# A change to a kernel

A Trainium2 kernel in raw Bass. Each change is traced through the code before it is run; then its result is given, and at the end why.

## The inputs

From the reference program:

~~~python
kernel_name = 'mk_seq_preln_d4_jaxref_r8_04e8bd'
~~~

The reference program's inputs, by name, type and shape:

~~~text
L0_attn_x: float32 [16, 256, 128]
L0_attn_Wq: float32 [128, 1024]
L0_attn_Wk: float32 [128, 1024]
L0_attn_Wv: float32 [128, 1024]
L0_attn_Wo: float32 [1024, 128]
L0_attn_W_feat: float32 [64, 128]
L0_ffn_W1: float32 [512, 128]
L0_ffn_W2: float32 [128, 512]
L0_ffn_ln_g: float32 [128]
L0_ffn_ln_b: float32 [128]
L0_ffn_router_W: float32 [64, 128]
L0_ffn_router_b: float32 [64]
L0_ffn_raw_U: float32 [64, 128]
L0_ffn_raw_V: float32 [64, 128]
L0_ffn_gamma: float32 [1, 1, 128]
L1_attn_w_q: float32 [128, 1024]
L1_attn_w_kv: float32 [128, 2048]
L1_attn_w_out: float32 [1024, 128]
L1_attn_b_out: float32 [128]
L1_attn_scale: float32 [1, 16, 1, 1]
L1_ffn_kernel: float32 [128, 128]
L1_ffn_bias: float32 [128]
L1_ffn_a: float32 [128, 16]
L1_ffn_b: float32 [16, 128]
L2_attn_Win: float32 [128, 512]
L2_attn_bin: float32 [512]
L2_attn_Wx: float32 [256, 40]
L2_attn_bx: float32 [40]
L2_attn_Wdt: float32 [8, 256]
L2_attn_bdt: float32 [256]
L2_attn_A_log: float32 [256, 16]
L2_attn_Dp: float32 [256]
L2_attn_Wout: float32 [256, 128]
L2_attn_bout: float32 [128]
L2_ffn_Wg: float32 [128, 8]
L2_ffn_bg: float32 [8]
L2_ffn_W1: float32 [8, 128, 512]
L2_ffn_b1: float32 [8, 512]
L2_ffn_W2: float32 [8, 512, 128]
L2_ffn_b2: float32 [8, 128]
L2_ffn_gamma: float32 [128]
L2_ffn_beta: float32 [128]
L3_attn_Wq: float32 [128, 128]
L3_attn_Wk: float32 [128, 128]
L3_attn_Wv: float32 [128, 128]
L3_attn_Wo: float32 [128, 128]
L3_attn_delta: float32 [128]
L3_attn_G1: float32 [128, 64]
L3_attn_G2: float32 [64, 128]
L3_attn_norm_w: float32 [128]
L3_ffn_Wqkv: float32 [6, 128, 3072]
L3_ffn_q_scale: float32 [6, 64]
L3_ffn_k_scale: float32 [6, 64]
L3_ffn_Wo: float32 [6, 1024, 128]
L3_ffn_ln_g: float32 [6, 128]
L3_ffn_ln_b: float32 [6, 128]
L3_ffn_W1: float32 [6, 128, 682]
L3_ffn_b1: float32 [6, 682]
L3_ffn_W2: float32 [6, 341, 128]
L3_ffn_b2: float32 [6, 128]
~~~

## The kernel

This version passes the check below. Parts that the changes do not touch are left out, as marked.

~~~python
from contextlib import ExitStack
import numpy as np
import concourse.bass as bass
from concourse import mybir
ALU = mybir.AluOpType
ACT = mybir.ActivationFunctionType
AX_X = mybir.AxisListType.X
F32 = mybir.dt.float32
U32 = mybir.dt.uint32
BF16 = mybir.dt.bfloat16
P = 128
BATCH, SEQ, D = 16, 256, 128
TILES = BATCH * SEQ // P
GT = 4
GN = GT * P
GROUPS = TILES // GT
GB = GN // SEQ
ST = SEQ // P
H, HD = 16, 64
PAIRS = H // 2
# ... lines 21 to 23 left out
DEPTH, WINDOW = 6, 32
MLP = D * 4 * 2 // 3
MLP_CHUNKS = [(lo, min(P, MLP - lo)) for lo in range(0, MLP, P)]
EXP_LN = "natural_log_exp_and_others"
KEYS0, CAUSAL = SEQ, SEQ + P
def signals(nc, ctx, names):
    return [ctx.enter_context(nc.semaphore(n)) for n in names.split()]
def restart(nc, sems):
    numbers = sorted(s.num for s in sems)
    starts = [n for n in numbers if n - 1 not in numbers]
    ends = [n + 1 for n in numbers if n + 1 not in numbers]
    for a, b in zip(starts, ends):
# ... lines 36 to 41 stand in the diff
        self.ident, self.bank = consts["ident"], bank
        self.stats, self.moments = sb("ln_stats_t", [P, GT, 6]), sb("ln_moments_t", [P, GT, 2])
        self.var, self.log, self.rstd = sb("ln_var_t", [P, GT]), sb("ln_log_t", [P, GT]), sb("ln_rstd_t", [P, GT])
        self.xn, self.xnT = room or (sb("ln_xn", [P, GT, D]), sb("ln_xnT", [P, GN]))
        self.sems = signals(nc, ctx, "ln_stats ln_moments ln_var ln_log ln_rstd ln_normed ln_turned ln_ready".replace("ln_", name + "_"))
# ... lines 47 to 52 stand in the diff
        for t in range(GT):
# ... lines 54 to 71 stand in the diff
            pe.transpose(self.bank[:, t * P:(t + 1) * P], self.xn[:, t, :], self.ident).then_inc(self.turned, 1)
def favor_attention(nc, x, banks, consts, w):
    EPS = 1e-6 * NF
    with ExitStack() as ctx:
        sb = lambda n, s: ctx.enter_context(nc.sbuf_tensor("favor_" + n, s, F32))
        ln = LayerNorm(nc, ctx, consts, banks[:, 7, :], "favor_ln")
        qs, ks = sb("qs", [P, 2, GN]), sb("ks", [P, 2, GN])
        qf, kf = sb("qf", [P, 2, GN]), sb("kf", [P, 2, GN])
        scores = sb("scores", [P, 2, GB, CAUSAL])
        v1 = sb("v1", [P, GT, H, HD + 1])
        den, rden = sb("den", [P, 2, GT]), sb("rden", [P, 2, GT])
        y, yT = sb("y", [P, 2, GT, D]), sb("yT", [P, PAIRS, GN])
        sems = signals(nc, ctx, "projected squared copied featured exped scored masked summed den_ready "
                                "rden_ready head_done v_projected v_copied y_turned y_copied out_ready added")
        (projected, squared, copied, featured, exped, scored, masked, summed, den_ready, rden_ready, head_done,
         v_projected, v_copied, y_turned, y_copied, out_ready, added) = sems
        sems = ln.sems + sems
        with nc.Block() as block:
            @block.sync
            def _(sp):
                sp.wait_ge(w["loaded"], w["total"])
# ... lines 93 to 98 left out
        with nc.Fori(0, GROUPS) as g:
            xg = x[:, bass.ds(g * GT, GT), :]
            with nc.Block() as block:
                @block.tensor
                def _(pe):
                    ln.tensor(pe)
                    pe.wait_ge(ln.ready, 1)
# ... lines 106 to 126 left out
                    def score(h):
# ... lines 128 to 130 left out
                        for b in range(GB):
# ... lines 132 to 136 left out
                            pe.matmul(banks[:, 4 + b, SEQ:CAUSAL], kf[:, h % 2, c + P:c + SEQ],
                                      qf[:, h % 2, c + P:c + SEQ], start=True, stop=True).then_inc(scored, 1)
# ... lines 139 to 205 left out
                def _(dve):
                    ln.vector(dve, xg)
                    def copy(h):
                        for n, s in enumerate((qs, ks)):
                            dve.wait_ge(projected, 2 * h + n + 1)
                            if h >= 2:
                                dve.wait_ge(featured, 2 * (h - 2) + n + 1)
                            dve.tensor_copy(s[0:HD, h % 2, :], banks[0:HD, n, :]).then_inc(copied, 1)
# ... lines 214 to 218 left out
                            dve.tensor_tensor(scores[:, h % 2, b, :], banks[:, 4 + b, 0:CAUSAL], consts["causal"],
                                              ALU.mult).then_inc(masked, 1)
                    def normalize(h):
                        dve.wait_ge(summed, h + 1)
                        out = banks[:, 6, 0:GT * (HD + 1)].rearrange("p (t e) -> p t e", e=HD + 1)
                        dve.tensor_scalar(den[:, h % 2, :], out[:, :, HD], EPS, None, ALU.add).then_inc(den_ready, 1)
                        dve.wait_ge(den_ready, h + 1)
                        dve.reciprocal(rden[:, h % 2, :], den[:, h % 2, :]).then_inc(rden_ready, 1)
                        dve.wait_ge(rden_ready, h + 1)
                        if h >= 4:
                            dve.wait_ge(y_turned, h // 2 - 1)
                        dve.tensor_tensor(y[:, h // 2 % 2, :, h % 2 * HD:(h % 2 + 1) * HD], out[:, :, 0:HD],
                                          spread(rden[:, h % 2, :], HD), ALU.mult)\
                            .then_inc(head_done, 1)
# ... lines 233 to 243 left out
def router_ffn(nc, x, banks, consts, w):
    DFF, NB, TOP, TAU, EPS = 512, 64, 8, 10.0, 1e-6
    CH = DFF // P
    with ExitStack() as ctx:
        sb = lambda n, s: ctx.enter_context(nc.sbuf_tensor("router_" + n, s, F32))
        ln = LayerNorm(nc, ctx, consts, banks[:, 2, :], "router_ln")
        ln2 = LayerNorm(nc, ctx, consts, banks[:, 3, :], "router_ln2")
        unT, vg = sb("unT", [P, NB]), sb("vg", [NB, D])
        rows, sq, ss, root = sb("unit_rows", [NB, 2, D]), sb("unit_sq", [NB, 2, D]), sb("unit_ss", [NB, 2]), sb("unit_root", [NB, 2])
# ... lines 253 to 256 left out
        steps, turned, read = signals(nc, ctx, "unit_steps unit_turned unit_read")
        sems = signals(nc, ctx, "widened gelu_done logits clipped exped alpha_ready top_ready left_ready phi_ready "
                                "total_ready tanh_ready eps_added coef_part coef_ready latent picked_part picked_ready "
                                "picked_turned picked_copied out_ready added")
# ... lines 261 to 263 left out
        sems = ln.sems + ln2.sems + [steps, turned, read] + sems
# ... lines 265 to 296 left out
        with nc.Fori(0, GROUPS) as g:
            xg = x[:, bass.ds(g * GT, GT), :]
# ... lines 299 to 387 left out
def cosine_attention(nc, x, banks, consts, w):
    HALF = INNER // 2
    UP = 2.0 ** 32
    with ExitStack() as ctx:
        sb = lambda n, s: ctx.enter_context(nc.sbuf_tensor("cosine_" + n, s, F32))
        ln = LayerNorm(nc, ctx, consts, banks[:, 7, :], "cosine_ln")
# ... lines 394 to 402 left out
        yT = lambda j: raw[:, 0, :, j * P:(j + 1) * P]
        sems = signals(nc, ctx, "projected squared copied reduced clamped logged rooted scaled unit_v unit_g qk_turned "
                                "qk_copied scored exped summed rden_ready head_done v_copied y_turned y_copied "
                                "out_ready added peak_ready npeak_ready")
# ... lines 407 to 409 left out
        sems = ln.sems + sems
# ... lines 411 to 427 left out
        with nc.Fori(0, GROUPS) as g:
            xg = x[:, bass.ds(g * GT, GT), :]
            with nc.Block() as block:
                @block.tensor
                def _(pe):
# ... lines 433 to 457 left out
                    def score(h):
# ... lines 459 to 463 left out
                        lo = HD * (h % 2)
# ... lines 465 to 508 left out
                def _(act):
# ... lines 510 to 532 left out
                    def exp(h):
                        for b in range(GB):
# ... lines 535 to 537 left out
                            act.activation(probs[:, h % 2, b, :], banks[:, 2 * (h % 2) + b, :], ACT.Exp,
                                           bias=npeak[:, h:h + 1], scale=peak[:, h:h + 1]).then_inc(exped, 1)
# ... lines 540 to 552 left out
                def _(dve):
# ... lines 554 to 590 left out
                    dve.tensor_tensor(xg, xg, banks[:, 4, :].rearrange("p (t d) -> p t d", d=D), ALU.add)\
                        .then_inc(added, 1)
            restart(nc, sems)
def int4_linear(nc, x, banks, consts, w):
    RANK, QMAX = 16, 7.0
    ROUND = 1.5 * 2.0 ** 23
    with ExitStack() as ctx:
        sb = lambda n, s: ctx.enter_context(nc.sbuf_tensor("int4_" + n, s, F32))
        ln = LayerNorm(nc, ctx, consts, banks[:, 2, :], "int4_ln")
        rowmax, allmax, step, rstep = sb("rowmax", [P, 1]), sb("allmax", [P, 1]), sb("step", [P, 1]), sb("rstep", [P, 1])
        wq, low = sb("wq", [P, D]), sb("low", [RANK, GN])
        quant, quant_max = signals(nc, ctx, "quant_steps quant_max")
        sems = signals(nc, ctx, "low_ready low_copied out_ready added")
        low_ready, low_copied, out_ready, added = sems
        sems = ln.sems + [quant, quant_max] + sems
        with nc.Block() as block:
            @block.sync
            def _(sp):
                sp.wait_ge(w["loaded"], w["total"])
        with nc.Block() as block:
            @block.vector
            def _(dve):
                dve.tensor_reduce(rowmax[:], w["kernel"][:], AX_X, ALU.max, apply_absolute_value=True).then_inc(quant, 1)
                dve.wait_ge(quant_max, 1)
                dve.tensor_scalar(step[:], allmax[:], 1.0 / QMAX, None, ALU.mult).then_inc(quant, 1)
                dve.wait_ge(quant, 2)
                dve.reciprocal(rstep[:], step[:]).then_inc(quant, 1)
# ... lines 618 to 626 left out
                dve.tensor_scalar(wq[:], wq[:], step[:], None, ALU.mult).then_inc(quant, 1)
            @block.gpsimd
            def _(pool):
                pool.wait_ge(quant, 1)
                pool.partition_all_reduce(allmax[:], rowmax[:], P, bass.bass_isa.ReduceOp.max).then_inc(quant_max, 1)
# ... lines 632 to 635 left out
        with nc.Fori(0, GROUPS) as g:
            xg = x[:, bass.ds(g * GT, GT), :]
            with nc.Block() as block:
                @block.tensor
                def _(pe):
                    ln.tensor(pe)
                    pe.wait_ge(ln.ready, 1)
                    pe.matmul(banks[0:RANK, 0, :], w["a"][:], ln.xnT[:], start=True, stop=True).then_inc(low_ready, 1)
# ... lines 644 to 649 left out
                    last.then_inc(out_ready, 1)
                @block.scalar
                def _(act):
                    ln.scalar(act)
                    act.wait_ge(low_ready, 1)
                    act.copy(low[:], banks[0:RANK, 0, :]).then_inc(low_copied, 1)
                @block.vector
                def _(dve):
                    ln.vector(dve, xg)
                    dve.wait_ge(out_ready, 1)
                    dve.tensor_tensor(xg, xg, banks[:, 1, :].rearrange("p (t d) -> p t d", d=D), ALU.add)\
                        .then_inc(added, 1)
            restart(nc, sems)
def state_space(nc, x, banks, consts, w):
    INNER_D, NS, RANK = 256, 16, 8
# ... lines 665 to 694 stand in the diff
                act.preload_act_table_set(EXP_LN)
                act.activation(a_neg[:], w["A_log"][:], ACT.Exp).then_inc(prep, 1)
            @block.vector
# ... lines 698 to 848 stand in the diff
    with ExitStack() as ctx:
        sb = lambda n, s, d=F32: ctx.enter_context(nc.sbuf_tensor("experts_" + n, s, d))
        ln = LayerNorm(nc, ctx, consts, banks[:, 7, :], "experts_ln")
        ln2 = LayerNorm(nc, ctx, consts, banks[:, 7, :], "experts_ln2")
        hT = sb("hT", [P, 2, CH, GN])
        peak, z, mass, rmass, prob = sb("peak", [P, GT]), sb("z", [P, GT, E]), sb("mass", [P, GT]), sb("rmass", [P, GT]), sb("prob", [P, GT, E])
        top, place, placef = sb("top", [P, GT, 8]), sb("place", [P, GT, 8], U32), sb("placef", [P, GT, 8])
        pair, rpair, share = sb("pair", [P, GT]), sb("rpair", [P, GT]), sb("share", [P, GT, TOP])
        part, weight, weightT = sb("part", [P, TOP, GT, E]), sb("weight", [P, GT, E]), sb("weightT", [E, GN])
        acc = sb("acc", [P, GT, D])
        sems = signals(nc, ctx, "logits peak_ready centred exped mass_ready rmass_ready prob_ready top_ready placed "
                                "place_copied pair_sum pair_eps rpair_ready share_ready parted weighted w_turned "
                                "w_copied bias_ready acc_ready widened gelu_done narrowed taken scaled_out shifted added")
        (logits, peak_ready, centred, exped, mass_ready, rmass_ready, prob_ready, top_ready, placed, place_copied,
         pair_sum, pair_eps, rpair_ready, share_ready, parted, weighted, w_turned, w_copied, bias_ready, acc_ready,
         widened, gelu_done, narrowed, taken, scaled_out, shifted, added) = sems
        sems = ln.sems + ln2.sems + sems
        with nc.Block() as block:
            @block.sync
            def _(sp):
                sp.wait_ge(w["loaded"], w["total"])
        with nc.Fori(0, GROUPS) as g:
            xg = x[:, bass.ds(g * GT, GT), :]
            with nc.Block() as block:
                @block.tensor
                def _(pe):
                    ln.tensor(pe)
                    pe.wait_ge(ln.ready, 1)
# ... lines 877 to 881 left out
                    def widen(e):
                        for c in range(CH):
# ... lines 884 to 886 left out
                            pe.matmul(banks[:, n % 2, :], w["W1"][:, e, c * P:(c + 1) * P], ln.xnT[:], start=True,
                                      stop=True).then_inc(widened, 1)
# ... lines 889 to 914 left out
                def _(act):
# ... lines 916 to 918 left out
                    act.activation(z[:], z[:], ACT.Exp).then_inc(exped, 1)
                    for n in range(E * CH):
                        e, c = n // CH, n % CH
                        act.wait_ge(widened, n + 1)
# ... lines 923 to 929 left out
                def _(dve):
                    ln.vector(dve, xg)
                    dve.wait_ge(logits, 1)
                    lo = banks[:, 2, 0:GT * E].rearrange("p (t e) -> p t e", e=E)
# ... lines 934 to 961 left out
                            dve.tensor_scalar(part[:, r, t, :], consts["count"], placef[:, t, r:r + 1],
                                              share[:, t, r:r + 1], ALU.is_equal, ALU.mult).then_inc(parted, 1)
# ... lines 964 to 989 left out
def gated_recurrence(nc, x, banks, consts, w):
    HEADS, HW, CHUNK, EPS = 2, 64, 64, 1e-5
    NC = GN // CHUNK
    SC = NC // GB
    with ExitStack() as ctx:
        sb = lambda n, s: ctx.enter_context(nc.sbuf_tensor("hgrn_" + n, s, F32))
        ln = LayerNorm(nc, ctx, consts, banks[:, 7, :], "hgrn_ln")
        ndelta = sb("ndelta", [P, 1])
        q, k, z, mag, logf, G = (sb("" + n, [P, GN]) for n in ("q", "k", "z", "mag", "logf", "G"))
# ... lines 999 to 1002 left out
        kv, S = sb("kv", [P, NC, D]), sb("S", [P, NC, D])
        o, osq, ms, lms, rms = sb("o", [CHUNK, NC, D]), sb("osq", [CHUNK, NC, D]), sb("ms", [CHUNK, NC * HEADS]), sb("lms", [CHUNK, NC * HEADS]), sb("rms", [CHUNK, NC * HEADS])
        oT = sb("oT", [P, GN])
        prep = signals(nc, ctx, "prep")[0]
        sems = signals(nc, ctx, "projected q_silu k_sigmoid z_biased low_copied v_ready v_copied gates gate_ready "
                                "mag_ready mag_exp mag_log logf_ready G_ready eG_ready enG_ready q_ready k_ready "
                                "keys_turned keys_copied att_ready att_masked kv_ready kv_scaled S_ready o_ready "
                                "o_gated o_squared ms_ready ms_eps ms_log rms_ready o_normed o_turned oT_ready "
                                "out_ready added")
# ... lines 1012 to 1015 left out
        sems = ln.sems + [prep] + sems
# ... lines 1017 to 1026 left out
                dve.tensor_scalar(ndelta[:], w["delta"][:], -1.0, None, ALU.mult)
        with nc.Fori(0, GROUPS) as g:
            xg = x[:, bass.ds(g * GT, GT), :]
            with nc.Block() as block:
# ... lines 1031 to 1112 left out
                def _(dve):
                    ln.vector(dve, xg)
                    dve.wait_ge(projected, 1)
                    dve.tensor_scalar(z[:], banks[:, 0, :], w["delta"][:], None, ALU.add).then_inc(z_biased, 1)
# ... lines 1117 to 1124 left out
                    dve.tensor_tensor_scan(G[:], consts["inside"], logf[:], 0.0, ALU.mult, ALU.add).then_inc(G_ready, 1)
# ... lines 1126 to 1138 left out
                    into = lambda c: (S[:, c + 1, :] if c % SC == 0 else kv[:, c, :])
# ... lines 1140 to 1170 left out
    last = pe.matmul(half[:, 1::ST, :], consts["carry"], y[:, 0::ST, D // 2:], start=False, stop=True)
# ... lines 1172 to 1177 left out
def local_step(nc, y, banks, consts, w, loaded, tables, tmp, sems, heads_of, make_of, mlp_of, parity,
# ... lines 1179 to 1184 left out
    CH = len(MLP_CHUNKS)
# ... lines 1186 to 1189 left out
     v_copied, o_turned, o_copied, out_ready, added, tabled, peaked) = attention
    (mlp_shifted, mlp_low_half, mlp_high_half, stats_done, moments_done, var_done, log_done, rstd_done, normed,
     ln_turned, ln_ready, gated, gate_taken, gelu_done, widened, hidden, biased, mlp_out_ready, joined) = mlp
# ... lines 1193 to 1197 left out
    ms, xn, xnT = tmp["mlp_ys"], tmp["mlp_xn"], tmp["mlp_xnT"]
    gate = hT = tmp["gate"]
# ... lines 1200 to 1205 left out
    A, B, M = make_of is not None, heads_of is not None, mlp_of is not None
# ... lines 1207 to 1224 left out
        n, rest = divmod(i - first, every)
        if rest == 0 and 0 <= n < units:
            do(n)
    with nc.Block() as block:
# ... lines 1229 to 1344 left out
        def _(act):
# ... lines 1346 to 1402 left out
            def gelu(_):
                full = sum(m == P for _, m in MLP_CHUNKS)
                rest = MLP_CHUNKS[-1][1]
# ... lines 1406 to 1430 left out
        def _(pool):
            if A and new_tables:
                pool.wait_ge(tabled, 3)
            for k in range(QK if A else 0):
# ... lines 1435 to 1438 left out
                for r in range(2):
                    lo, other = slice(32 * r, 32 * r + 32), slice(32 - 32 * r, 64 - 32 * r)
# ... lines 1441 to 1448 left out
        def _(dve):
# ... lines 1450 to 1484 left out
            def normalize(h):
                dve.wait_ge(summed, h + 1)
                out = banks[:, V_BANK, 0:GT * (HD + 1)].rearrange("p (t e) -> p t e", e=HD + 1)
                dve.reciprocal(rden[:, h % 2, :], out[:, :, HD]).then_inc(rden_ready, 1)
                dve.wait_ge(rden_ready, h + 1)
                if h >= 4:
                    dve.wait_ge(o_turned, h // 2 - 1)
                dve.tensor_tensor(o[:, h // 2 % 2, :, h % 2 * HD:(h % 2 + 1) * HD], out[:, :, 0:HD],
                                  spread(rden[:, h % 2, :], HD), ALU.mult).then_inc(head_done, 1)
# ... lines 1494 to 1558 left out
def local_layers(nc, x, banks, consts, t, out):
    f = "L3_ffn_"
    y = x
    with ExitStack() as ctx:
        sb = lambda n, s: ctx.enter_context(nc.sbuf_tensor("local_" + n, s, F32))
# ... lines 1564 to 1581 left out
        with ExitStack() as inner:
# ... lines 1583 to 1603 left out
            with nc.Fori(0, GROUPS) as g:
                xg = x[:, bass.ds(g * GT, GT), :]
# ... lines 1606 to 1615 left out
        def moves(layer):
# ... lines 1617 to 1624 left out
            rest = MLP_CHUNKS[-1][1]
# ... lines 1626 to 1644 left out
        with ExitStack() as inner:
            sems = signals(nc, inner, ATTENTION_SIGNALS), signals(nc, inner, MLP_SIGNALS)
            step = lambda *args, **more: local_step(nc, y, banks, consts, lw, loaded, tables, tmp, sems, *args, **more)
# ... lines 1648 to 1667 left out
        with nc.Block() as block:
            @block.sync
            def _(sp):
                sp.dma_start(back, residual).then_inc(returned, 16)
# ... lines 1672 to 1676 left out
class Weights:
    def __init__(self, nc, ctx, t, stage, prefix):
        self.nc, self.ctx, self.t, self.prefix, self.stage = nc, ctx, t, prefix, stage
        self.moves, self.tiles = [], {"loaded": signals(nc, ctx, stage + "_loaded")[0]}
    def add(self, name, shape, source):
        tile = self.ctx.enter_context(self.nc.sbuf_tensor(f"{self.stage}_w_{name}", shape, F32))
        self.tiles[name] = tile
# ... lines 1684 to 1686 left out
    def load(self, sp):
        for tile, source in self.moves:
            sp.dma_start(tile, source).then_inc(self.tiles["loaded"], 16)
def weights(nc, ctx, t):
    row = lambda a: a.rearrange("(o n) -> o n", o=1)
# ... lines 1692 to 1727 left out
    mamba = Weights(nc, ctx, t, "mamba", f)
    mamba.add("Win", [P, 512], t[f + "Win"])
    mamba.add("bin", [P, 4], t[f + "binT"])
    mamba.add("Wdp", [P, 2, 8], t[f + "Wx"].rearrange("(c p) n -> p c n", p=P)[:, :, 0:8])
    mamba.add("Wbc", [P, 2, 192], t[f + "Wbc"].rearrange("(c p) n -> p c n", p=P))
    mamba.add("bdp", [8, 1], column(t[f + "bx"][0:8]))
    mamba.add("bbc", [96, 2], t[f + "bbc"])
    mamba.add("Wdt", [8, 256], t[f + "Wdt"])
    mamba.add("bdt", [P, 2], t[f + "bdtT"])
    mamba.add("A_log", [P, 2, 16], t[f + "A_log"].rearrange("(c p) n -> p c n", p=P))
# ... lines 1738 to 1743 stand in the diff
    experts.add("bg", [1, 8], row(t[f + "bg"]))
    experts.add("W1", [P, 8, 512], t[f + "W1"].rearrange("e d f -> d e f"))
    experts.add("b1", [P, 32], t[f + "b1T"])
    experts.add("W2", [P, 8, 4, D], t[f + "W2"].rearrange("e (c p) d -> p e c d", p=P))
    experts.add("b2", [8, D], t[f + "b2"])
    experts.add("gamma", [P, D], t[f + "gamma"].partition_broadcast(P))
    experts.add("beta", [P, D], t[f + "beta"].partition_broadcast(P))
    f = "L3_attn_"
    hgrn = Weights(nc, ctx, t, "hgrn", f)
    for n, m in (("Wq", D), ("Wk", D), ("Wv", D), ("G1", 64), ("Wo", D)):
        hgrn.add(n, [P, m], t[f + n])
    hgrn.add("G2", [64, D], t[f + "G2"])
    hgrn.add("delta", [P, 1], column(t[f + "delta"]))
    hgrn.add("norm_w", [P, 1], column(t[f + "norm_w"]))
    return {"favor": favor, "router": router, "cosine": cosine, "int4": int4, "mamba": mamba, "experts": experts,
            "hgrn": hgrn}
RUN = {"favor": favor_attention, "router": router_ffn, "cosine": cosine_attention, "int4": int4_linear,
       "mamba": state_space, "experts": expert_ffn, "hgrn": gated_recurrence}
def build(nc, t, out, stages):
    with ExitStack() as ctx:
        sb = lambda n, s, d=F32: ctx.enter_context(nc.sbuf_tensor(n, s, d))
        banks = ctx.enter_context(nc.psum_tensor("banks", [P, 8, 512], F32))
        x = sb("x", [P, TILES, D])
        consts = {n: sb(n, list(t[n].shape))[:] for n in ("ident", "ones", "next", "carry", "band")}
# ... lines 1768 to 1774 stand in the diff
            def _(sp):
                sp.dma_start(x[:], t["L0_attn_x"].rearrange("b (t p) d -> p (b t) d", p=P)).then_inc(x_loaded, 16)
                for n in consts:
                    sp.dma_start(consts[n], t[n]).then_inc(consts_loaded, 16)
                for w in ws.values():
                    w.load(sp)
                sp.wait_ge(x_loaded, 16)
                sp.wait_ge(consts_loaded, 16 * len(consts))
        for stage in stages:
            if stage != "local":
                RUN[stage](nc, x, banks, consts, ws[stage].tiles)
        with nc.Block() as block:
            @block.sync
            def _(sp):
                for w in ws.values():
                    sp.wait_ge(w.tiles["loaded"], w.tiles["total"])
# ... lines 1791 to 1793 left out
        with nc.Block() as block:
            @block.sync
            def _(sp):
                sp.dma_start(out.rearrange("b (t p) d -> p (b t) d", p=P), x[:]).then_inc(stored, 16)
                sp.wait_ge(stored, 16)
def rotary():
# ... lines 1800 to 1804 left out
    scale = base[None, :].astype(np.float64) ** ((at - SEQ // 2) / (WINDOW // 2))[:, None]
# ... lines 1806 to 1809 left out
def shape_constants():
    i = np.arange(P)
    ahead = np.arange(P + WINDOW)[None, :] - i[:, None]
    seen = np.where((ahead >= 0) & (ahead <= WINDOW), 0.0, -1e30).astype(np.float32)
    band = np.concatenate([seen, seen[:, :P]], 1)
    tri = (i[:, None] <= i[None, :]).astype(np.float32)
    return {"ident": np.eye(P, dtype=np.float32), "causal": np.concatenate([tri, np.ones((P, P), np.float32), tri], 1),
            "ones": np.ones((P, P), np.float32),
            "pick": np.tile(np.repeat(np.eye(32, 16, dtype=np.float32), P, 1), (3, 1)),
            "count": np.tile(np.arange(8, dtype=np.float32), (P, 1)),
            "inside": np.tile((np.arange(GN) % 64 != 0).astype(np.float32), (P, 1)),
# ... lines 1821 to 1847 left out
~~~

## The check

Each version is built for the chip and then run in the instruction-level simulator with its race detector on. The run must end, and the outputs must be finite and agree with the reference within bounds. A version can fail by a data race, a semaphore race, a deadlock, NaN or inf, wrong values, a read of memory that it has not written, or a refusal by the build. The simulator fills memory that was never written with NaN and refuses most reads of bytes that still belong to an earlier tile.

## Change 1, to the kernel above

~~~diff
--- before.py
+++ after.py
@@ -36,6 +36,14 @@
         nc.all_engine_barrier(sems_to_clear=range(a, b))
 def spread(a, n):
     return a.unsqueeze(-1).broadcast_to([*a.shape, n])
+def pipeline(nc, step):
+    step(None, 0, 1)
+    with nc.Fori(0, (GROUPS - 2) // 2) as pair:
+        g = 2 * pair
+        step(g, g + 1, 0)
+        step(g + 1, g + 2, 1)
+    step(GROUPS - 2, GROUPS - 1, 0)
+    step(GROUPS - 1, None, 1)
 class LayerNorm:
     def __init__(self, nc, ctx, consts, bank, name, room=None):
         sb = lambda n, s: ctx.enter_context(nc.sbuf_tensor(n.replace("ln", name, 1), s, F32))
@@ -47,6 +55,9 @@
         (self.stats_done, self.moments_done, self.var_done, self.log_done, self.rstd_done, self.normed,
          self.turned, self.ready) = self.sems
     def vector(self, dve, x):
+        self.gather_moments(dve, x)
+        self.normalize(dve, x)
+    def gather_moments(self, dve, x):
         for t in range(GT):
             dve.bn_stats(self.stats[:, t, :], x[:, t, :]).then_inc(self.stats_done, 1)
         dve.wait_ge(self.stats_done, GT)
@@ -54,18 +65,23 @@
             dve.bn_aggr(self.moments[:, t, :], self.stats[:, t, :]).then_inc(self.moments_done, 1)
         dve.wait_ge(self.moments_done, GT)
         dve.tensor_scalar(self.var[:], self.moments[:, :, 1], LN_EPS, None, ALU.add).then_inc(self.var_done, 1)
+    def normalize(self, dve, x):
         dve.wait_ge(self.rstd_done, 1)
         for t in range(GT):
             dve.tensor_scalar(self.xn[:, t, :], x[:, t, :], self.moments[:, t, 0:1], self.rstd[:, t:t + 1],
                               ALU.subtract, ALU.mult).then_inc(self.normed, 1)
     def scalar(self, act, copy=True):
+        self.root(act)
+        if copy:
+            self.copy(act)
+    def root(self, act):
         act.wait_ge(self.var_done, 1)
         act.activation(self.log[:], self.var[:], ACT.Ln).then_inc(self.log_done, 1)
         act.wait_ge(self.log_done, 1)
         act.activation(self.rstd[:], self.log[:], ACT.Exp, scale=-0.5).then_inc(self.rstd_done, 1)
-        if copy:
-            act.wait_ge(self.turned, GT)
-            act.copy(self.xnT[:], self.bank).then_inc(self.ready, 1)
+    def copy(self, act):
+        act.wait_ge(self.turned, GT)
+        act.copy(self.xnT[:], self.bank).then_inc(self.ready, 1)
     def tensor(self, pe):
         for t in range(GT):
             pe.wait_ge(self.normed, t + 1)
@@ -665,30 +681,33 @@
     SPLIT = 3 * 32
     CH = INNER_D // P
     with ExitStack() as ctx:
-        sb = lambda n, s: ctx.enter_context(nc.sbuf_tensor("mamba_" + n, s, F32))
-        ln = LayerNorm(nc, ctx, consts, banks[:, 7, :], "mamba_ln")
+        sb = lambda n, s, d=F32: ctx.enter_context(nc.sbuf_tensor("mamba_" + n, s, d))
+        ln = LayerNorm(nc, ctx, consts, banks[:, 0, :], "mamba_ln")
         a_neg = sb("a_neg", [P, CH, NS])
-        xs, gate = sb("xs", [P, CH, GN]), sb("gate", [P, CH, GN])
-        dp = sb("dp", [RANK, GN])
+        xs_of, gate_of, delta_of, dx_of = (sb(n, [P, 2, CH, GN]) for n in ("xs", "gate", "delta", "dx"))
         whole = sb("b_and_c", [SPLIT, 2, GN])
-        parts = ctx.enter_context(nc.sbuf_tensor("mamba_parts", [SPLIT, 2, GN], BF16))
-        pick = ctx.enter_context(nc.sbuf_tensor("mamba_pick", [SPLIT, NS * P], BF16))
-        v, mag, delta, dx = (sb(n, [P, CH, GN]) for n in ("dt_in", "dt_mag", "delta", "dx"))
-        decay, drive, state, seen = (sb(n, [P, 2, CH, GN]) for n in ("decay", "drive", "state", "seen"))
+        parts_of = sb("parts", [SPLIT, 2, 2, GN], BF16)
+        pick = sb("pick", [SPLIT, NS * P], BF16)
+        v = sb("dt_in", [P, CH, GN])
+        dp = ln.xn[0:RANK].rearrange("p t d -> p (t d)")
+        decay, drive, state = (sb(n, [P, 2, CH, GN]) for n in ("decay", "drive", "state"))
+        seen = sb("seen", [P, 3, CH, GN])
         c_wide = sb("c_wide", [P, 2, GN])
-        yT = sb("yT", [P, CH, GN])
-        prep = signals(nc, ctx, "prep")[0]
-        sems = signals(nc, ctx, "widened xs_ready gate_ready lowered dp_biased whole_ready high_part rest middle_part low_part dt_ready dt_biased mag_ready mag_exp "
-                                "mag_log delta_ready dx_ready b_spread c_spread c_copied decayed driven scanned "
-                                "read_out gathered skip_added gated out_ready added")
-        (widened, xs_ready, gate_ready, lowered, dp_biased, whole_ready, high_part, rest, middle_part, low_part, dt_ready, dt_biased, mag_ready, mag_exp, mag_log,
-         delta_ready, dx_ready, b_spread, c_spread, c_copied, decayed, driven, scanned, read_out, gathered, skip_added,
-         gated, out_ready, added) = sems
+        rows = drive[0:SPLIT].rearrange("p a c n -> p (a c n)")
+        prep, pick_loaded = signals(nc, ctx, "prep pick_loaded")
+        sems = signals(nc, ctx, "widened xs_ready gate_ready lowered dp_biased whole_ready high_part rest middle_part "
+                                "low_part dt_ready dt_biased mag_ready mag_exp mag_log delta_ready dx_ready b_spread "
+                                "c_spread c_copied decayed driven scanned read_out gathered skip_added gated out_ready added")
+        (widened, xs_ready, gate_ready, lowered, dp_biased, whole_ready, high_part, rest, middle_part, low_part,
+         dt_ready, dt_biased, mag_ready, mag_exp, mag_log, delta_ready, dx_ready, b_spread, c_spread, c_copied, decayed,
+         driven, scanned, read_out, gathered, skip_added, gated, out_ready, added) = sems
         sems = ln.sems + [prep] + sems
         with nc.Block() as block:
             @block.sync
             def _(sp):
                 sp.wait_ge(w["loaded"], w["total"])
+                sp.dma_start(rows, w["pick"]).then_inc(pick_loaded, 16)
+                sp.wait_ge(pick_loaded, 16)
         with nc.Block() as block:
             @block.scalar
             def _(act):
@@ -698,151 +717,203 @@
             def _(dve):
                 dve.wait_ge(prep, 1)
                 dve.tensor_scalar(a_neg[:], a_neg[:], -1.0, None, ALU.mult).then_inc(prep, 1)
-                dve.tensor_copy(pick[:], consts["pick"])
+                dve.tensor_copy(pick[:], rows)
                 for r in range(2):
                     for c in range(CH):
                         for b in range(GB):
                             dve.memset(decay[:, r, c, b * SEQ:b * SEQ + 1], 0.0)
         restart(nc, sems)
-        with nc.Fori(0, GROUPS) as g:
-            xg = x[:, bass.ds(g * GT, GT), :]
+        MEASURE, NORMALIZE, TURN, TURNED, WIDEN, SILU, LOWER, BIAS, LOWER_C, BIAS_C, LAST_DT, SPLIT_ALL, SOFTPLUS, DELTA = \
+            0, 1, 2, 3, 4, 4, 6, 7, 8, 9, 10, 11, 12, 13
+        def step(scan_of, make_of, parity):
+            S, A = scan_of is not None, make_of is not None
+            xg = x[:, bass.ds(scan_of * GT, GT), :] if S else None
+            xa = x[:, bass.ds(make_of * GT, GT), :] if A else None
+            xs, gate, delta, dx = (a[:, parity] for a in (xs_of, gate_of, delta_of, dx_of))
+            xs_new, gate_new, delta_new, dx_new = (a[:, 1 - parity] for a in (xs_of, gate_of, delta_of, dx_of))
+            yT = xs
+            mag = delta_new
+            parts, parts_new = parts_of[:, parity], parts_of[:, 1 - parity]
             with nc.Block() as block:
                 @block.tensor
                 def _(pe):
-                    ln.tensor(pe)
-                    pe.wait_ge(ln.ready, 1)
-                    for c in range(2 * CH):
-                        pe.matmul(banks[:, c, :], w["Win"][:, c * P:(c + 1) * P], ln.xnT[:], start=True, stop=True)\
-                            .then_inc(widened, 1)
-                    pe.wait_ge(xs_ready, CH)
-                    for n, (name, lo, m) in enumerate((("Wdp", 0, RANK), ("Wbc", 0, SPLIT), ("Wbc", SPLIT, SPLIT))):
+                    def lower(n):
+                        name, lo, m = (("Wdp", 0, RANK), ("Wbc", 0, SPLIT), ("Wbc", SPLIT, SPLIT))[n]
                         for c in range(CH):
-                            last = pe.matmul(banks[0:m, 4 + n, :], w[name][:, c, lo:lo + m], xs[:, c, :],
+                            last = pe.matmul(banks[0:m, n % 2, :], w[name][:, c, lo:lo + m], xs_new[:, c, :],
                                              start=(c == 0), stop=(c == CH - 1))
                         last.then_inc(lowered, 1)
-                    pe.wait_ge(dp_biased, 1)
-                    for c in range(CH):
-                        pe.matmul(banks[:, c, :], w["Wdt"][:, c * P:(c + 1) * P], dp[:], start=True, stop=True)\
+                    def dt(c):
+                        pe.matmul(banks[:, 1 - c, :], w["Wdt"][:, c * P:(c + 1) * P], dp, start=True, stop=True)\
                             .then_inc(dt_ready, 1)
-                    pe.wait_ge(low_part, 1)
-                    pe.wait_ge(gate_ready, CH)
+                    def make(n):
+                        if n == TURN:
+                            ln.tensor(pe)
+                        if n == WIDEN:
+                            pe.wait_ge(ln.ready, 1)
+                            for c in range(2 * CH):
+                                if c >= 2:
+                                    pe.wait_ge(xs_ready, c - 1)
+                                pe.matmul(banks[:, c % 2, :], w["Win"][:, c * P:(c + 1) * P], ln.xnT[:], start=True, stop=True)\
+                                    .then_inc(widened, 1)
+                        if n == LOWER:
+                            pe.wait_ge(xs_ready, CH)
+                            pe.wait_ge(gate_ready, CH)
+                            lower(0)
+                            lower(1)
+                        if n == LOWER_C:
+                            pe.wait_ge(dp_biased, 1)
+                            lower(2)
+                            pe.wait_ge(whole_ready, 1)
+                            dt(0)
+                        if n == LAST_DT:
+                            pe.wait_ge(whole_ready, 2)
+                            dt(1)
                     def gather(n):
                         pe.wait_ge(read_out, n + 1)
                         for c in range(CH):
-                            last = pe.matmul(banks[:, 6 + c, :], consts["ident"], seen[:, n % 2, c, :],
+                            last = pe.matmul(banks[:, 6 + c, :], consts["ident"], seen[:, n % 3, c, :],
                                              start=(n == 0), stop=(n == NS - 1))
                         last.then_inc(gathered, 1)
                     for n in range(NS):
-                        row = pick[:, n * P:(n + 1) * P]
-                        if n >= 2:
-                            pe.wait_ge(driven, n - 1)
-                        pe.matmul(banks[:, 2 + n % 2, :], row, parts[:, 0, :], start=True, stop=True).then_inc(b_spread, 1)
-                        if n >= 2:
-                            pe.wait_ge(c_copied, n - 1)
-                        pe.matmul(banks[:, 4 + n % 2, :], row, parts[:, 1, :], start=True, stop=True).then_inc(c_spread, 1)
-                        if n:
-                            gather(n - 1)
-                    gather(NS - 1)
-                    pe.wait_ge(gated, CH)
-                    for t in range(GT):
-                        o = banks[:, 0, t * P:(t + 1) * P]
-                        for c in range(CH):
-                            pe.matmul(o, yT[:, c, t * P:(t + 1) * P], w["Wout"][:, c, :], start=(c == 0), stop=False)
-                        last = pe.matmul(o, consts["ones"][0:1, 0:P], w["bout"][:], start=False, stop=True)
-                    last.then_inc(out_ready, 1)
+                        if S:
+                            row = pick[:, n * P:(n + 1) * P]
+                            if n >= 2:
+                                pe.wait_ge(driven, n - 1)
+                            pe.matmul(banks[:, 2 + n % 2, :], row, parts[:, 0, :], start=True, stop=True).then_inc(b_spread, 1)
+                            if n >= 2:
+                                pe.wait_ge(c_copied, n - 1)
+                            pe.matmul(banks[:, 4 + n % 2, :], row, parts[:, 1, :], start=True, stop=True).then_inc(c_spread, 1)
+                            if n >= 2:
+                                gather(n - 2)
+                        if A:
+                            make(n)
+                    if S:
+                        gather(NS - 2)
+                        gather(NS - 1)
+                        if A:
+                            pe.wait_ge(dt_biased, CH)
+                        pe.wait_ge(gated, CH)
+                        for t in range(GT):
+                            o = banks[:, 0, t * P:(t + 1) * P]
+                            for c in range(CH):
+                                pe.matmul(o, yT[:, c, t * P:(t + 1) * P], w["Wout"][:, c, :], start=(c == 0), stop=False)
+                            last = pe.matmul(o, consts["ones"][0:1, 0:P], w["bout"][:], start=False, stop=True)
+                        last.then_inc(out_ready, 1)
                 @block.scalar
                 def _(act):
-                    act.preload_act_table_set(EXP_LN)
-                    ln.scalar(act)
-                    for c in range(CH):
-                        act.wait_ge(widened, c + 1)
-                        act.activation(xs[:, c, :], banks[:, c, :], ACT.Silu, bias=w["bin"][:, c:c + 1]).then_inc(xs_ready, 1)
-                    for c in range(CH):
-                        act.wait_ge(widened, CH + c + 1)
-                        act.activation(gate[:, c, :], banks[:, CH + c, :], ACT.Silu, bias=w["bin"][:, CH + c:CH + c + 1])\
-                            .then_inc(gate_ready, 1)
-                    act.preload_act_table_set(EXP_LN)
-                    act.wait_ge(dt_biased, CH)
-                    act.activation(mag[:], v[:], ACT.Abs).then_inc(mag_ready, 1)
-                    act.wait_ge(mag_ready, 1)
-                    act.activation(mag[:], mag[:], ACT.Exp, scale=-1.0).then_inc(mag_exp, 1)
-                    act.wait_ge(mag_exp, 1)
-                    act.activation(mag[:], mag[:], ACT.Ln, bias=1.0).then_inc(mag_log, 1)
-                    act.wait_ge(delta_ready, 1)
+                    def make(n):
+                        if n == MEASURE:
+                            ln.root(act)
+                        if n == TURNED:
+                            ln.copy(act)
+                        if n == SILU:
+                            for c in range(2 * CH):
+                                into, ready = (xs_new, xs_ready) if c < CH else (gate_new, gate_ready)
+                                act.wait_ge(widened, c + 1)
+                                act.activation(into[:, c % CH, :], banks[:, c % 2, :], ACT.Silu, bias=w["bin"][:, c:c + 1])\
+                                    .then_inc(ready, 1)
+                            act.preload_act_table_set(EXP_LN)
+                        if n == SOFTPLUS:
+                            act.wait_ge(dt_biased, CH)
+                            act.activation(mag[:], v[:], ACT.Abs).then_inc(mag_ready, 1)
+                            act.wait_ge(mag_ready, 1)
+                            act.activation(mag[:], mag[:], ACT.Exp, scale=-1.0).then_inc(mag_exp, 1)
+                            act.wait_ge(mag_exp, 1)
+                            act.activation(mag[:], mag[:], ACT.Ln, bias=1.0).then_inc(mag_log, 1)
                     for n in range(NS):
-                        if n >= 2:
-                            act.wait_ge(scanned, CH * (n - 1))
-                        for c in range(CH):
-                            into = decay[:, n % 2, c, :].rearrange("p (b s) -> p b s", s=SEQ)[:, :, 1:]
-                            act.activation(into, delta[:, c, :].rearrange("p (b s) -> p b s", s=SEQ)[:, :, 1:], ACT.Exp,
-                                           scale=a_neg[:, c, n:n + 1]).then_inc(decayed, 1)
-                        act.wait_ge(c_spread, n + 1)
-                        if n >= 2:
-                            act.wait_ge(read_out, n - 1)
-                        act.copy(c_wide[:, n % 2, :], banks[:, 4 + n % 2, :]).then_inc(c_copied, 1)
+                        if S:
+                            if n >= 2:
+                                act.wait_ge(scanned, CH * (n - 1))
+                            for c in range(CH):
+                                into = decay[:, n % 2, c, :].rearrange("p (b s) -> p b s", s=SEQ)[:, :, 1:]
+                                act.activation(into, delta[:, c, :].rearrange("p (b s) -> p b s", s=SEQ)[:, :, 1:], ACT.Exp,
+                                               scale=a_neg[:, c, n:n + 1]).then_inc(decayed, 1)
+                            act.wait_ge(c_spread, n + 1)
+                            if n >= 2:
+                                act.wait_ge(read_out, n - 1)
+                            act.copy(c_wide[:, n % 2, :], banks[:, 4 + n % 2, :]).then_inc(c_copied, 1)
+                        if A:
+                            make(n)
                 @block.gpsimd
                 def _(pool):
-                    for n in range(NS):
+                    for n in range(NS if S else 0):
                         pool.wait_ge(scanned, CH * (n + 1))
                         pool.wait_ge(c_copied, n + 1)
-                        if n >= 2:
-                            pool.wait_ge(gathered, n - 1)
-                        pool.tensor_tensor(seen[:, n % 2, :, :], state[:, n % 2, :, :],
+                        if n >= 3:
+                            pool.wait_ge(gathered, n - 2)
+                        pool.tensor_tensor(seen[:, n % 3, :, :], state[:, n % 2, :, :],
                                            c_wide[:, n % 2:n % 2 + 1, :].broadcast_to([P, CH, GN]), ALU.mult)\
                             .then_inc(read_out, 1)
                 @block.vector
                 def _(dve):
-                    ln.vector(dve, xg)
-                    dve.wait_ge(lowered, 1)
-                    dve.tensor_scalar(dp[:], banks[0:RANK, 4, :], w["bdp"][:], None, ALU.add).then_inc(dp_biased, 1)
-                    for n in range(2):
+                    def bias_whole(n):
                         dve.wait_ge(lowered, n + 2)
-                        dve.tensor_scalar(whole[:, n, :], banks[0:SPLIT, 5 + n, :], w["bbc"][:, n:n + 1], None, ALU.add)\
+                        dve.tensor_scalar(whole[:, n, :], banks[0:SPLIT, 1 - n, :], w["bbc"][:, n:n + 1], None, ALU.add)\
                             .then_inc(whole_ready, 1)
-                    for c in range(CH):
+                    def bias_dt(c):
                         dve.wait_ge(dt_ready, c + 1)
-                        dve.tensor_scalar(v[:, c, :], banks[:, c, :], w["bdt"][:, c:c + 1], None, ALU.add).then_inc(dt_biased, 1)
-                    dve.wait_ge(whole_ready, 2)
-                    dve.tensor_copy(parts[:], whole[:]).then_inc(high_part, 1)
-                    for lo, hi in ((32, 64), (64, SPLIT)):
-                        dve.wait_ge(high_part, 1)
-                        dve.tensor_tensor(whole[lo:hi], whole[lo:hi], parts[lo:hi], ALU.subtract).then_inc(rest, 1)
-                    for n, (lo, hi) in enumerate(((32, 64), (64, SPLIT))):
-                        dve.wait_ge(rest, n + 1)
-                        dve.tensor_copy(parts[lo:hi], whole[lo:hi]).then_inc(middle_part, 1)
-                    dve.wait_ge(middle_part, 2)
-                    dve.tensor_tensor(parts[64:SPLIT], whole[64:SPLIT], parts[64:SPLIT], ALU.subtract).then_inc(low_part, 1)
-                    dve.wait_ge(dt_biased, CH)
-                    dve.wait_ge(mag_log, 1)
-                    dve.scalar_tensor_tensor(delta[:], v[:], 0.0, mag[:], ALU.max, ALU.add).then_inc(delta_ready, 1)
-                    dve.wait_ge(delta_ready, 1)
-                    dve.wait_ge(xs_ready, CH)
-                    dve.tensor_tensor(dx[:], delta[:], xs[:], ALU.mult).then_inc(dx_ready, 1)
-                    dve.wait_ge(dx_ready, 1)
+                        dve.tensor_scalar(v[:, c, :], banks[:, 1 - c, :], w["bdt"][:, c:c + 1], None, ALU.add).then_inc(dt_biased, 1)
+                    def make(n):
+                        if n == MEASURE:
+                            ln.gather_moments(dve, xa)
+                        if n == NORMALIZE:
+                            ln.normalize(dve, xa)
+                        if n == BIAS:
+                            dve.wait_ge(lowered, 1)
+                            dve.tensor_scalar(dp, banks[0:RANK, 0, :], w["bdp"][:], None, ALU.add).then_inc(dp_biased, 1)
+                            bias_whole(0)
+                        if n == BIAS_C:
+                            bias_whole(1)
+                            bias_dt(0)
+                        if n == SPLIT_ALL:
+                            bias_dt(1)
+                            dve.tensor_copy(parts_new, whole[:]).then_inc(high_part, 1)
+                            for lo, hi in ((32, 64), (64, SPLIT)):
+                                dve.wait_ge(high_part, 1)
+                                dve.tensor_tensor(whole[lo:hi], whole[lo:hi], parts_new[lo:hi], ALU.subtract).then_inc(rest, 1)
+                            for m, (lo, hi) in enumerate(((32, 64), (64, SPLIT))):
+                                dve.wait_ge(rest, m + 1)
+                                dve.tensor_copy(parts_new[lo:hi], whole[lo:hi]).then_inc(middle_part, 1)
+                            dve.wait_ge(middle_part, 2)
+                            dve.tensor_tensor(parts_new[64:SPLIT], whole[64:SPLIT], parts_new[64:SPLIT], ALU.subtract)\
+                                .then_inc(low_part, 1)
+                        if n == DELTA:
+                            dve.wait_ge(mag_log, 1)
+                            dve.scalar_tensor_tensor(delta_new, v[:], 0.0, mag[:], ALU.max, ALU.add).then_inc(delta_ready, 1)
+                            dve.wait_ge(delta_ready, 1)
+                            dve.wait_ge(xs_ready, CH)
+                            dve.tensor_tensor(dx_new, delta_new, xs_new, ALU.mult).then_inc(dx_ready, 1)
                     for n in range(NS):
-                        if n >= 2:
-                            dve.wait_ge(scanned, CH * (n - 1))
-                        dve.wait_ge(b_spread, n + 1)
-                        dve.tensor_tensor(drive[:, n % 2, :, :], dx[:],
-                                          banks[:, 2 + n % 2:3 + n % 2, :].broadcast_to([P, CH, GN]), ALU.mult)\
-                            .then_inc(driven, 1)
-                        dve.wait_ge(driven, n + 1)
-                        if n >= 2:
-                            dve.wait_ge(read_out, n - 1)
+                        if S:
+                            if n >= 2:
+                                dve.wait_ge(scanned, CH * (n - 1))
+                            dve.wait_ge(b_spread, n + 1)
+                            dve.tensor_tensor(drive[:, n % 2, :, :], dx,
+                                              banks[:, 2 + n % 2:3 + n % 2, :].broadcast_to([P, CH, GN]), ALU.mult)\
+                                .then_inc(driven, 1)
+                        if A:
+                            make(n)
+                        if S:
+                            dve.wait_ge(driven, n + 1)
+                            if n >= 2:
+                                dve.wait_ge(read_out, n - 1)
+                            for c in range(CH):
+                                dve.wait_ge(decayed, CH * n + c + 1)
+                                dve.tensor_tensor_scan(state[:, n % 2, c, :], decay[:, n % 2, c, :], drive[:, n % 2, c, :],
+                                                       0.0, ALU.mult, ALU.add).then_inc(scanned, 1)
+                    if S:
+                        dve.wait_ge(gathered, NS)
                         for c in range(CH):
-                            dve.wait_ge(decayed, CH * n + c + 1)
-                            dve.tensor_tensor_scan(state[:, n % 2, c, :], decay[:, n % 2, c, :], drive[:, n % 2, c, :],
-                                                   0.0, ALU.mult, ALU.add).then_inc(scanned, 1)
-                    dve.wait_ge(gathered, NS)
-                    for c in range(CH):
-                        dve.scalar_tensor_tensor(yT[:, c, :], xs[:, c, :], w["Dp"][:, c:c + 1], banks[:, 6 + c, :],
-                                                 ALU.mult, ALU.add).then_inc(skip_added, 1)
-                        dve.wait_ge(skip_added, c + 1)
-                        dve.tensor_tensor(yT[:, c, :], yT[:, c, :], gate[:, c, :], ALU.mult).then_inc(gated, 1)
-                    dve.wait_ge(out_ready, 1)
-                    dve.tensor_tensor(xg, xg, banks[:, 0, :].rearrange("p (t d) -> p t d", d=D), ALU.add)\
-                        .then_inc(added, 1)
+                            dve.scalar_tensor_tensor(yT[:, c, :], xs[:, c, :], w["Dp"][:, c:c + 1], banks[:, 6 + c, :],
+                                                     ALU.mult, ALU.add).then_inc(skip_added, 1)
+                            dve.wait_ge(skip_added, c + 1)
+                            dve.tensor_tensor(yT[:, c, :], yT[:, c, :], gate[:, c, :], ALU.mult).then_inc(gated, 1)
+                        dve.wait_ge(out_ready, 1)
+                        dve.tensor_tensor(xg, xg, banks[:, 0, :].rearrange("p (t d) -> p t d", d=D), ALU.add)\
+                            .then_inc(added, 1)
             restart(nc, sems)
+        pipeline(nc, step)
 def expert_ffn(nc, x, banks, consts, w):
     E, TOP, DFF, EPS = 8, 2, 512, 1e-8
     CH = DFF // P
@@ -1738,6 +1809,7 @@
     mamba.add("Dp", [P, 2], t[f + "DpT"])
     mamba.add("Wout", [P, 2, D], t[f + "Wout"].rearrange("(c p) d -> p c d", p=P))
     mamba.add("bout", [1, D], row(t[f + "bout"]))
+    mamba.tiles["pick"] = t["pick"]
     f = "L2_ffn_"
     experts = Weights(nc, ctx, t, "experts", f)
     experts.add("Wg", [P, 8], t[f + "Wg"])
@@ -1768,7 +1840,7 @@
         x_loaded, consts_loaded, stored = signals(nc, ctx, "x_loaded consts_loaded stored")
         held = ctx.enter_context(ExitStack())
         consts |= {n: held.enter_context(nc.sbuf_tensor(n, list(t[n].shape), F32))[:]
-                   for n in ("causal", "pick", "count", "inside", "blocks")}
+                   for n in ("causal", "count", "inside", "blocks")}
         ws = weights(nc, held, t)
         with nc.Block() as block:
             @block.sync
~~~

### Trace

1. Hunks in diff order.
 - `pipeline` is added: prologue, `Fori` over pairs, two closing steps.
 - `LayerNorm` is cut into `gather_moments`, `normalize`, `root` and `copy`.
 - The mamba buffers change. `xs_of`, `gate_of`, `delta_of`, `dx_of` and `parts_of` get two halves, and `seen` gets three slots. `dp` becomes a view of `ln.xn`, `rows` a view of `drive`, `yT` is `xs` and `mag` is `delta_new`. The LN bank moves from 7 to 0, and `pick_loaded` is new.
 - The preamble loads `rows` by DMA and copies it to `pick`.
 - The loop body becomes `step(scan_of, make_of, parity)`.
 - `w["pick"]` names the DRAM tensor, and `consts` loses `pick`.

2. Group and parity order. `GROUPS` = 32/4 = 8. `step(None,0,1)` makes group 0 into half 0. The `Fori` runs pair = 0, 1, 2, with scans 0/1, 2/3, 4/5 and makes 1/2, 3/4, 5/6. Then come `step(6,7,0)` and `step(7,None,1)`. Scan 0 at parity 0 reads half 0 while group 1 goes to half 1; scan 1 at parity 1 reads half 1 while group 2 goes to half 0. Scan 7 at parity 1 reads half 1, written by `step(6,7,0)`. Each group is normalised before its own residual add, and `xa` and `xg` are always different groups.

3. Preamble. `rows` is `drive[0:96]` flattened to 2*2*512 = 2048 floats; the host's pick is 96 by 2048. SP waits `pick_loaded` 16, the full DMA count, before its block ends, and DVE copies in the next block. The first write of `drive` is two steps of barriers later. No other printed line uses `consts["pick"]`.

4. Banks 0 and 1 during make. Transposes fill bank 0 at n=2, and ACT copies it at n=3 and raises `ready`. PE at n=4 waits `ready`, then writes banks 0 and 1. For c=2 it waits `xs_ready` 1, for c=3 `xs_ready` 2, so ACT has read each bank. At n=6 `gate_ready` 2 frees both; `lower(0)` takes bank 0 and `lower(1)` bank 1. DVE at n=7 reads bank 0 (`dp`) and `1 - 0` = bank 1. At n=8 `dp_biased` 1 precedes `lower(2)` into bank 0, and `whole_ready` 1 precedes `dt(0)` into bank 1. At n=9 DVE reads bank 0 on `lowered` 3 and bank 1 on `dt_ready` 1. At n=10 `whole_ready` 2 precedes `dt(1)` into bank 0, read at n=11. The output matmuls reuse bank 0 only after `pe.wait_ge(dt_biased, CH)`. Scan banks 2 to 7 are disjoint.

5. Is `dp` safe inside `ln.xn`? Its write follows `lowered` 1, raised by a PE matmul issued after the transposes, which complete in program order. Its last reader is `dt(1)`, and `normalize` next writes `xn` after a barrier.

6. DVE lost `wait_ge(whole_ready, 2)` before `tensor_copy(parts_new, whole[:])`. The Trainium skill's VectorE page says DRAIN does not make a same-engine read-after-write safe, so another path is needed. `bias_dt(1)` waits `dt_ready` 2; PE raised that after `wait_ge(whole_ready, 2)`. The order is transitive. Likewise `v` is read at n=13 after `mag_log`, which ACT raised after `dt_biased` 2. `low_part` and `dx_ready` are consumed only in the next step, across `restart`.

7. In-place views. `mag` lies in `delta_new`, while ACT's decay reads the other half. `delta_new` is then written over `mag` elementwise with one pattern. `yT` over `xs`: this half was read for `dx` in the previous step only. Then `skip_added` guards the gate multiply and `gated` guards PE.

8. Scan slots. `seen` n%3: pool at n=3 waits `gathered` 1, freeing slot 0; at n=15 it waits 13, so gather(12) is done, again slot 0. `state` and `c_wide` still wait `read_out` n-1, and `drive` and `decay` wait `scanned` 2(n-1). PE gathers n-2 for n = 2..15, then 14 and 15: sixteen, with `start` on 0 and `stop` on 15. DVE waits `gathered` 16.

9. Can the new waits close a cycle?
 - n=0: ACT emits decay and `c_copied`, then waits `var_done`; DVE gives this before its scan.
 - n=1: DVE waits `rstd_done` from ACT n=0. n=2: PE waits `normed` from DVE n=1.
 - n=4: PE waits `xs_ready` from ACT n=4, which needs `scanned` 6, `c_spread` 5 and `read_out` 3. The spread was issued earlier in PE's n=4; DVE n=2 and pool n=2 need nothing later.
 - n=7: DVE waits `lowered` from PE n=6, which needs `driven` 5 and `read_out` 5, from DVE n=4.
 - n=8: PE waits `dp_biased` from DVE n=7. That DVE trip needed `b_spread` 8, which PE n=7 gave.
 - n=9 DVE on PE n=8; n=10 PE on DVE n=9; n=11 DVE on PE n=10; n=12 ACT on DVE n=11, its decay for n=12 issued first; n=13 DVE on ACT n=12.
 Each wait points backwards, so no cycle closes. With S false the same chain runs alone.

10. Operands. Pool touches only `seen`, `state` and `c_wide`, all SBUF. `whole` and `parts_new` slices start at equal partitions, 32 or 64. Each DVE instruction has at most one PSUM tensor. EXP_LN is active at every step start, since it is preloaded in the preamble and again after Silu.

11. Space. Doubling four buffers adds 16 KiB, `parts` 2 and `seen` 4; `mag` and `yT` free 4 each, `dp` 2 and `consts["pick"]` 8. The net is +4 KiB in this stage. The total cannot be formed from the printed lines.

12. `pick_loaded` is not in `sems`, so no `restart` clears it, and it keeps 16 when the stage's `ExitStack` closes. Within the stage it is used once. `restart` computes `starts` and `ends` around gaps, so the missing number is not cleared by accident and breaks nothing here. Could a later stage receive the same number at 16? If so, an early wait there would pass too soon. The pre-loop signals `prep` and `quant` are put in `sems`. What happens to a semaphore's value at release is not shown, and the Trainium skill does not say. This stays open.

13. Weighing. Every traced order inside the stage closes; the riskiest new access is DVE's read of `whole` without its own wait, closed by `pe.wait_ge(whole_ready, 2)` before `dt(1)`. The one residue is the uncleared `pick_loaded`, an early read in a later stage if its number returns dirty. The forecast is a pass, with that reservation.

Verdict before the run: it passes the check (chance of passing: 68 in 100).

### Result

The version passed the check.

## Why change 1 passed

A near version deadlocked:

~~~text
DeadlockException: Deadlock detected!
simulate(): machine quiescent with 38 timeline(s) still parked — deadlock:
  core 0 I-3132: parked on SemWait { wait: SyncWait { sync_type: semaphore, id: 232, ant_name: Some("xs_ready"), wait_mode: sem_ge_imm, wait_value: Some(1), wait_reg: None }, receive_overhead_ns: 29 }
  core 0 I-3283: parked on SemWait { wait: SyncWait { sync_type: semaphore, id: 249, ant_name: Some("c_spread"), wait_mode: sem_ge_imm, wait_value: Some(6), wait_reg: None }, receive_overhead_ns: 4 }
[cut]
~~~

From that version to this one:

~~~diff
--- before.py
+++ after.py
@@ -56,7 +56,7 @@
          self.turned, self.ready) = self.sems
     def vector(self, dve, x):
-        self.measure(dve, x)
+        self.gather_moments(dve, x)
         self.normalize(dve, x)
-    def measure(self, dve, x):
+    def gather_moments(self, dve, x):
         for t in range(GT):
             dve.bn_stats(self.stats[:, t, :], x[:, t, :]).then_inc(self.stats_done, 1)
@@ -725,5 +725,5 @@
         restart(nc, sems)
         MEASURE, NORMALIZE, TURN, TURNED, WIDEN, SILU, LOWER, BIAS, LOWER_C, BIAS_C, LAST_DT, SPLIT_ALL, SOFTPLUS, DELTA = \
-            0, 1, 2, 3, 4, 5, 6, 7, 8, 9, 10, 11, 12, 13
+            0, 1, 2, 3, 4, 4, 6, 7, 8, 9, 10, 11, 12, 13
         def step(scan_of, make_of, parity):
             S, A = scan_of is not None, make_of is not None
@@ -857,5 +857,5 @@
                     def make(n):
                         if n == MEASURE:
-                            ln.measure(dve, xa)
+                            ln.gather_moments(dve, xa)
                         if n == NORMALIZE:
                             ln.normalize(dve, xa)
~~~

The easiest place to break is trip n=4. PE issues `widened` 1 and 2, then holds its in-order queue at `pe.wait_ge(xs_ready, c - 1)` with value 1 for c=2. Only ACT's SILU raises `xs_ready`. In this version `SILU` equals `WIDEN` (both 4). Before `make(4)`, ACT's trip 4 waits for `scanned` 6, `c_spread` 5 and `read_out` 3. The first and last come from DVE's and pool's trips n=2, and PE issued the spread earlier in its own trip 4. SILU then reads bank 0 on `widened` 1, and PE goes on.

The near version had SILU at 5. ACT would reach it only after `act.wait_ge(c_spread, n + 1)`, which is 6. PE issues that spread at n=5, behind its wait for `xs_ready` 1. The message shows both ends: I-3132 on `xs_ready` 1 and I-3283 on `c_spread` 6. It names no engines, but the code places the first wait on PE and the second on ACT. The cycle arises in the first step where both S and A hold. The prologue has no c_spread wait.

The rule comes from the code. Two queues that exchange banks 0 and 1 within one make stage must not have in between one side's next scan wait for a signal that the other side gives only after the wait that holds it. The rename to `gather_moments` changes no instruction.

The trace in hindsight. The forecast was right. Step 9 decided it: at n=4 it lists ACT's needs as `scanned` 6, `c_spread` 5, `read_out` 3, and notes that "The spread was issued earlier in PE's n=4". Its closing words, "Each wait points backwards", are false. At n=4 PE waits on ACT's same trip for `xs_ready` 1 and 2, and ACT waits on PE's same trip for `widened` 1 to 4. At n=0 ACT waits on DVE's same trip. Only the order inside the trip keeps this acyclic. The n=7 line also credits `read_out` 5 to DVE; pool raises it, after DVE's scans of n=4, so the conclusion there stands. Step 12 rested on unshown release behaviour of `pick_loaded`. The pass shows no fault from it in this simulated build; the chip was not run. Step 11's unformed total is settled by the build.

To carry over. When a kernel's stages are spread over the trips of a scan and two engines hand the same PSUM banks back and forth, check that no per-trip wait between the halves of the exchange needs a signal that the other engine gives only after the wait that holds it.
